# A change to a kernel

A Trainium2 kernel in raw Bass for eight cores. Each change is traced through the code before it is run; then its result is given, and at the end why.

## The inputs

From the reference program:

~~~python
kernel_name = 'mk_prb_d2_jaxref_r8_879a21'
~~~

The reference program's inputs, by name, type and shape, before any split over the cores:

~~~text
L0_attn_inputs: float32 [4, 512, 512]
L0_attn_conv_w: float32 [3, 512, 384]
L0_attn_conv_b: float32 [384]
L0_attn_wq: float32 [128, 16, 64]
L0_attn_bq: float32 [16, 64]
L0_attn_wk: float32 [128, 16, 64]
L0_attn_bk: float32 [16, 64]
L0_attn_wv: float32 [128, 16, 64]
L0_attn_bv: float32 [16, 64]
L0_attn_wo: float32 [16, 64, 128]
L0_attn_bo: float32 [128]
L0_attn_proj_w: float32 [128, 512]
L0_attn_proj_b: float32 [512]
L0_ffn_W_base: float32 [512, 512]
L0_ffn_b_base: float32 [512]
L0_ffn_W_router: float32 [8, 512]
L0_ffn_A_stack: float32 [8, 16, 512]
L0_ffn_B_stack: float32 [8, 512, 16]
L1_attn_wq: float32 [512, 512]
L1_attn_bq: float32 [512]
L1_attn_wk: float32 [512, 512]
L1_attn_bk: float32 [512]
L1_attn_wv: float32 [512, 512]
L1_attn_bv: float32 [512]
L1_attn_wl: float32 [512, 512]
L1_attn_bl: float32 [512]
L1_ffn_qweight_gu: uint32 [64, 2752]
L1_ffn_qzeros_gu: uint32 [4, 344]
L1_ffn_scales_gu: float32 [4, 2752]
L1_ffn_g_idx_gu: int32 [512]
L1_ffn_qweight_down: uint32 [172, 512]
L1_ffn_qzeros_down: uint32 [10, 64]
L1_ffn_scales_down: float32 [10, 512]
L1_ffn_g_idx_down: int32 [1376]
~~~

## The kernel

This version passes the check below. Parts that the changes do not touch are left out, as marked.

~~~python
import math
from contextlib import ExitStack
import concourse.bass as bass
from concourse import mybir
F32 = mybir.dt.float32
BF16 = mybir.dt.bfloat16
U32 = mybir.dt.uint32
U16 = mybir.dt.uint16
U8 = mybir.dt.uint8
I32 = mybir.dt.int32
ALU = mybir.AluOpType
ACT = mybir.ActivationFunctionType
AX_X = mybir.AxisListType.X
P = 128
CORES = 8
BATCH, SEQ, D = 4, 512, 512
L = BATCH * SEQ // CORES
HALVES = SEQ // L
NT = L // P
KD = D // P
EPS = 1e-5
TAPS = 3
LC = L + TAPS - 1
NTC = -(-LC // P)
W = 128
H0, DH0 = 16, 64
HG = 4
NHG = H0 // HG
NBLK = L // P
STEPS = NHG * NBLK
NPAIR = H0 * DH0 // P
NE, RANK = 8, 16
ER = NE * RANK
AR = ER + NE
LORA_SCALE = 32.0 / RANK
N_CONV = TAPS * KD * 3 * W
# ... lines 37 to 39 left out
R_WK = R_WQ + H0 * DH0
R_WV = R_WK + H0 * DH0
R_AR = R_WV + H0 * DH0
R_BASE = R_AR + KD * AR
R_WO = R_BASE + KD * D
R_PROJ = R_WO + NPAIR * W
R_B = R_PROJ + D
N_REST = R_B + D
REST_LOADS = [(R_WQ, R_WK), (R_WK, R_WV), (R_WV, R_AR), (R_AR, R_BASE), (R_BASE, R_WO), (R_WO, R_PROJ), (R_PROJ, N_REST)]
# ... lines 49 to 54 stand in the diff
HPT = P // DH1
NQ = D // P
NQK = 2 * NQ
TPG = 4
NG = P // TPG
NCH = NT
HB = NG // 2
OB = 4
OA = NG // OB
INTER = 1376
FT = -(-INTER // P)
NPACK = 8
G_GU, G_D = D // P, INTER // P
GU_COLS = 2 * FT * P
GU_ROW = GU_COLS + GU_COLS // NPACK
D_ROW = D + D // NPACK
# ... lines 71 to 73 left out
N_BF = 36
# ... lines 75 to 80 left out
def carrier_of(nc, ctx, name):
    s = ctx.enter_context(nc.semaphore(name))
# ... lines 83 to 85 left out
class Sbuf:
# ... lines 87 to 92 left out
    def small(self, name, shape, dt=F32):
        t = self(name, shape, dt, self.next)
        self.next += self.bytes_of(shape, dt)
        return t
# ... lines 97 to 99 left out
        return first
    def row(self, offset, shapes):
        made = []
        for name, shape, dt in shapes:
            made.append(self(name, shape, dt, offset))
# ... lines 105 to 122 stand in the diff
    gn = sb("gn", [P, N_INDEX])
    mx = sb("mx", [P, 3, HG])
    nmx = sb("nmx", [P, 3, HG])
    sums = sb("sums", [P, 3, HG])
    rsum = sb("rsum", [P, 3, HG])
    stats = sb("stats", [P, NTC, 6])
    mv = sb("mv", [P, NTC, 2])
    veps = sb("veps", [P, NTC])
    rstd = sb("rstd", [P, NTC])
    mhalf = sb("mhalf", [P, NTC])
    rmx = sb("rmx", [P, NT])
    rp = sb("rp", [P, NT, NE])
    rs = sb("rs", [P, NT])
# ... lines 136 to 138 left out
    wsel = sb("wsel", [P, NT, 2])
    eq = sb("eq", [P, 2, NT, NE])
    comb = sb("comb", [P, NT, NE])
    MM, SC, PT, AV, BASE = 0, 2, 4, 5, 6
    CONV = (MM, MM + 1, BASE)
    XT = SC
    carry = carrier_of(nc, ctx, "carrier")
    const_in, brow_in, ident_in, index_loaded = (sem(n) for n in "const_in brow_in ident_in index_loaded".split())
    conv_in = [sem(f"conv_in{n}") for n in range(N_CONV_LOADS)]
    rest_in = [sem(f"rest_in{n}") for n in range(len(REST_LOADS))]
    x_in = [sem(f"x_in{t}") for t in range(NTC)]
    res_in, packed_in = sem("res_in"), sem("packed_in")
    gu_in = [sem(f"gu_in{k}") for k in range(KD)]
# ... lines 152 to 158 stand in the diff
    q_full, k_full, v_full, ar_full = sem("q_full"), sem("k_full"), sem("v_full"), sem("ar_full")
    q_ready, k_even_ready, k_odd_ready, v_ready, har_ready = sem("q_ready"), sem("k_even_ready"), sem("k_odd_ready"), sem("v_ready"), sem("har_ready")
    router_exp, router_chain, comb_ready = sem("router_exp"), sem("router_chain"), sem("comb_ready")
    sc_full, mx_ready, nmx_ready, exp_done = sem("sc_full"), sem("mx_ready"), sem("nmx_ready"), sem("exp_done")
    rsum_ready, prob_ready, tr_full, probT_ready = sem("rsum_ready"), sem("prob_ready"), sem("tr_full"), sem("probT_ready")
    av_done, o_ready, wo_done = sem("av_done"), sem("o_ready"), sem("wo_done")
    hT_full, hT_ready, a_ready = sem("hT_full"), sem("hT_ready"), sem("a_ready")
    res_ready, base_full, x1_ready, st1_done = sem("res_ready"), keep["base_full"], sem("x1_ready"), keep["st1_done"]
    N_CONST = 4
    S_ROUTER = (1, 2, 3, 4, 5, 6)
# ... lines 169 to 178 stand in the diff
    def tile_rows(t):
        return min(P, LC - t * P)
    def on_sync(sp):
        for t in range(NTC):
            sp.dma_start(xin[0:tile_rows(t), t, :], x[t * P:t * P + tile_rows(t), :]).then_inc(x_in[t], 16)
        sp.dma_start(idf[:], ident).then_inc(ident_in, 16)
        sp.dma_start(w_conv[:, 0:CONV_LOAD], w_conv_in[:, 0:CONV_LOAD]).then_inc(conv_in[0], 16)
        sp.dma_start(sh[:], index_in).then_inc(index_loaded, 16)
        for n in range(1, N_CONV_LOADS):
            c = slice(n * CONV_LOAD, (n + 1) * CONV_LOAD)
            sp.dma_start(w_conv[:, c], w_conv_in[:, c]).then_inc(conv_in[n], 16)
        sp.dma_start(bf[:], bias_f).then_inc(const_in, 16)
        sp.dma_start(idb[:], ident_bf).then_inc(const_in, 16)
        sp.dma_start(neg[:], causal).then_inc(const_in, 16)
        sp.dma_start(io8[:], iota8).then_inc(const_in, 16)
        def rest(n):
            c = slice(*REST_LOADS[n])
# ... lines 196 to 235 stand in the diff
        def queries(hg):
            act.wait_ge(q_full, hg + 1)
            for hp in range(2):
                act.activation(qh[:, 2 * hg + hp, :], ps[:, mm_bank("q", hg), hp * L:(hp + 1) * L], ACT.Identity,
                               bias=bias(B_Q + 2 * hg + hp)).then_inc(q_ready, 1)
        def even_keys(hg):
            act.wait_ge(k_full, hg + 1)
            r = slice(0, DH0)
            for hp in range(2):
                act.activation(kh[r, 2 * hg + hp, 0, :], ps[r, mm_bank("k", hg), hp * L:(hp + 1) * L], ACT.Identity,
# ... lines 246 to 254 left out
        def outputs(hg):
            act.wait_ge(av_done, NBLK * (hg + 1))
# ... lines 257 to 259 left out
        for k in range(0, KD, 2):
            act.wait_ge(xt_done, k + 1)
            act.activation(xT[:, k, :], ps[:, XT + k, 0:LC], ACT.Copy).then_inc(xT_act, 1)
        act.wait_ge(const_in, 16 * N_CONST)
        for m in range(3):
            act.wait_ge(conv_full, m + 1)
            act.activation(conv[:, m, :], ps[:, CONV[m], 0:L], ACT.Identity, bias=bias(B_CONV + m)).then_inc(conv_ready, 1)
        act.wait_ge(kh_zeroed, 2)
# ... lines 268 to 270 left out
        act.activation(har[:], ps[:, mm_bank("ar"), 0:NT * AR].rearrange("p (t n) -> p t n", t=NT), ACT.Copy).then_inc(har_ready, 1)
        queries(1)
        even_keys(1)
        for s in range(STEPS + 3):
# ... lines 275 to 284 left out
            if s == STEPS:
                act.wait_ge(hT_full, 1)
                act.activation(hT[:], ps[:, mm_bank("hT"), 0:L], ACT.Copy).then_inc(hT_ready, 1)
        act.wait_ge(wo_done, 1)
        act.activation(a[:], ps[:, mm_bank("wo"), 0:L], ACT.Identity, bias=bias(B_O)).then_inc(a_ready, 1)
    def on_dve(dve):
        def norm():
# ... lines 292 to 295 left out
            for t in range(NTC):
                dve.wait_ge(st_done, NTC)
                carry(dve)
                dve.bn_aggr(mv[0:tile_rows(t), t, :], stats[0:tile_rows(t), t, :]).then_inc(st_done, 1)
            dve.wait_ge(st_done, 2 * NTC)
            dve.tensor_scalar(veps[:], mv[:, :, 1], EPS, None, ALU.add).then_inc(ve_ready, 1)
            dve.wait_ge(rstd_ready, 1)
            for t in range(NTC):
                v = xin[0:tile_rows(t), t, :]
                dve.tensor_scalar(v, v, mv[0:tile_rows(t), t, 0:1], rstd[0:tile_rows(t), t:t + 1], ALU.subtract, ALU.mult).then_inc(xn_ready, 1)
        def indices():
# ... lines 307 to 311 left out
            parts = ((slice(0, KD), G_GU), (slice(KD, KD + FT), G_D))
            for c, g in parts:
                e = dve.tensor_scalar(gn[:, c], gf[:, c], 0.0, float(g), ALU.is_lt, ALU.mult)
            step(2, e)
            step(3, dve.tensor_tensor(gf[:], gf[:], gn[:], ALU.add))
            for c, g in parts:
                e = dve.tensor_scalar(gf[:, c], gf[:, c], 0.0, float(g - 1), ALU.max, ALU.min)
            step(I_STEPS, e)
            dve.tensor_copy(idx[:], gf[:]).then_inc(index_ready, 1)
        def gu_nibbles():
# ... lines 322 to 347 stand in the diff
            for hp in range(2):
                dve.tensor_scalar(kh[r, 2 * hg + hp, 1, :], ps[r, mm_bank("k", hg), hp * L:(hp + 1) * L],
                                  bf[r, B_K + 2 * hg + hp:B_K + 2 * hg + hp + 1], None, ALU.add).then_inc(k_odd_ready, 1)
        def values(hg):
            dve.wait_ge(v_full, hg + 1)
            n = HG * DH0
            dve.tensor_copy(vh[:, :, hg * n:(hg + 1) * n], ps[:, mm_bank("v", hg), :].rearrange("p (b n) -> p b n", b=NBLK)).then_inc(v_ready, 1)
# ... lines 355 to 357 left out
        def router_shift():
            dve.wait_ge(har_ready, 1)
            chain(1, dve.tensor_reduce(rmx[:], har[:, :, ER:AR], AX_X, ALU.max))
# ... lines 361 to 389 left out
        def router_weigh():
            for t in range(NT):
                hv = har[:, t, 0:ER].rearrange("p (e r) -> p e r", e=NE)
                dve.scalar_tensor_tensor(hv, hv, LORA_SCALE, spread(comb[:, t, :], RANK), ALU.mult, ALU.mult).then_inc(comb_ready, 1)
        ROUTER = (router_shift, router_probs, router_top, router_share, router_combine, router_weigh)
        def maxes(s):
            dve.wait_ge(sc_full, s + 1)
            dve.tensor_reduce(mx[:, s % 3, :], ps[:, SC + s % 2, :].rearrange("p (h k) -> p h k", h=HG), AX_X, ALU.max).then_inc(mx_ready, 1)
# ... lines 398 to 400 left out
            dve.tensor_scalar(nmx[:, s % 3, :], mx[:, s % 3, :], -DH0 ** -0.5, None, ALU.mult).then_inc(nmx_ready, 1)
# ... lines 402 to 404 left out
                dve.wait_ge(prob_ready, s - 2)
            dve.reciprocal(rsum[:, s % 3, :], sums[:, s % 3, :]).then_inc(rsum_ready, 1)
        def probT_copy(s):
            dve.wait_ge(tr_full, s + 1)
# ... lines 409 to 425 stand in the diff
            odd_keys(hg)
            values(hg)
        for s in range(STEPS + 3):
            if s < STEPS:
                maxes(s)
            if s % NBLK == 0 and s // NBLK + AHEAD < NHG:
                odd_keys(s // NBLK + AHEAD)
            if 1 <= s <= STEPS:
                recips(s - 1)
            if 2 <= s < STEPS + 2:
                probT_copy(s - 2)
            if s % NBLK == 1 and s // NBLK + AHEAD < NHG:
# ... lines 438 to 457 stand in the diff
            for k in range(KD):
                for t in range(NTC):
                    r = tile_rows(t)
                    last = pe.transpose(ps[:, XT + k, t * P:t * P + r], xin[0:r, t, k * P:(k + 1) * P], idf[0:r, 0:r])
                last.then_inc(xt_done, 1)
        def convolution():
            for j in range(TAPS):
                for k in range(KD):
                    c = (j * KD + k) * 3 * W
# ... lines 467 to 476 left out
        def project_q(hg):
            if hg == 0:
                pe.wait_ge(conv_ready, 1)
                pe.wait_ge(rest_in[0], 16)
# ... lines 481 to 489 left out
        def project_k(hg):
            if hg == 0:
                pe.wait_ge(conv_ready, 2)
                pe.wait_ge(rest_in[1], 16)
# ... lines 494 to 501 left out
        def project_v(hg):
            pe.wait_ge(q_ready, 2 * hg + 2)
            if hg == 0:
                pe.wait_ge(conv_ready, 3)
                pe.wait_ge(rest_in[2], 16)
# ... lines 507 to 510 left out
            last.then_inc(v_full, 1)
        def tokens(t):
            return slice(1 + t * P, 1 + (t + 1) * P)
        def project_ar():
            pe.wait_ge(k_even_ready, 2)
            pe.wait_ge(k_odd_ready, 2)
            pe.wait_ge(rest_in[3], 16)
            for t in range(NT):
                for k in range(KD):
                    last = pe.matmul(ps[:, mm_bank("ar"), t * AR:(t + 1) * AR], xT[:, k, tokens(t)], w[:, R_AR + k * AR:R_AR + (k + 1) * AR],
                                     start=(k == 0), stop=(k == KD - 1))
            last.then_inc(ar_full, 1)
# ... lines 523 to 529 stand in the diff
                pe.wait_ge(q_ready, 2 * hg + 2)
                pe.wait_ge(k_even_ready, 2 * hg + 2)
                pe.wait_ge(k_odd_ready, 2 * hg + 2)
            if s >= 2:
                pe.wait_ge(exp_done, s - 1)
            bank = ps[:, SC + s % 2, :]
            pe.matmul(bank, idb[:], neg[:], start=True, stop=False, skip_group_check=True)
            for hp in range(2):
                last = pe.matmul(bank[:, hp * 2 * P:(hp + 1) * 2 * P], qh[:, 2 * hg + hp, b * P:(b + 1) * P],
                                 kh[:, 2 * hg + hp, :, b * P:(b + 1) * P], start=False, stop=(hp == 1), skip_group_check=True)
# ... lines 540 to 559 left out
        def out_proj(hg):
            pe.wait_ge(o_ready, 2 * hg + 2)
            if hg == 0:
                pe.wait_ge(v_ready, NHG)
                pe.wait_ge(rest_in[5], 16)
# ... lines 565 to 569 left out
        def adapters_turned():
            pe.wait_ge(comb_ready, NT)
            pe.wait_ge(k_even_ready, 2 * NHG)
            pe.wait_ge(k_odd_ready, 2 * NHG)
# ... lines 574 to 608 left out
        pe.wait_ge(rest_in[6], 16)
        for t in range(NT):
            pe.matmul(ps[:, BASE + t, :], hT[:, t * P:(t + 1) * P], w[:, R_B:R_B + D], start=False, stop=False, skip_group_check=True)
        out_proj(NHG - 1)
        pe.wait_ge(a_ready, 1)
        for t in range(NT):
            pe.matmul(ps[:, BASE + t, :], a[:, t * P:(t + 1) * P], w[:, R_PROJ:R_PROJ + D], start=False, stop=True, skip_group_check=True).then_inc(base_full, 1)
    return on_sync, on_pool, on_act, on_dve, on_pe
def layer1(nc, ctx, at, ps, bias_f, bv1, d_table, qk_dram, out, keep):
    x1, idf, w1, gu, d, idx, mv, w1_loaded, dpk, sh, bf = (keep[n] for n in "x1 idf w1 gu d idx mv1 w1_loaded dpk sh bf".split())
    def sem(name):
        return ctx.enter_context(nc.semaphore(name))
    sb = at.small
    NH = 4
    third = 4 * KD * D
# ... lines 624 to 640 stand in the diff
    TR, XT = SC, SC
# ... lines 642 to 649 stand in the diff
             "d_nib d_z_turned d_z_split d_sum d_made")
    s_ = {n: sem(n) for n in names.split()}
    def v_view(c):
        return vT[:, c, :].rearrange("p (d g) -> p g d", g=NG)
    def gu_tile(m, k, up):
        c = (2 * m + up) * P
        return gu[:, k, c:c + P]
# ... lines 657 to 663 stand in the diff
            sp.wait_ge(s_["lo_ready"], u + 1)
            sp.dma_start(qk_dram[u // NQ, u % NQ].rearrange("w p t -> p w t"), qk3[:, u, :, :]).then_inc(qk_out[u // NQ], 16)
            if u % NQ == NQ - 1:
                n, dst, parts = ((0, qb, QPARTS), (1, kb, KPARTS))[u // NQ]
                sp.wait_ge(qk_out[n], 16 * NQ)
                for place, part in enumerate(parts):
                    src = bass.AP(qk_dram.tensor, (n * NQ * 3 + part) * P * L, [[HPT * L, DH1], [3 * P * L, NQ], [1, HPT * L]])
                    own = dst[place:KS:len(parts), :, :].rearrange("p (u h) t -> p u (h t)", h=HPT)
                    sp.dma_start(own, src).then_inc(qk_in, 16)
        for t in range(NT):
            sp.wait_ge(s_["y_done"], t + 1)
            sp.dma_start(out[t * P:(t + 1) * P, :], x1[:, t, :]).then_inc(out_out, 16)
        sp.wait_ge(out_out, 16 * NT)
    def on_pool(pool):
        def gather(n):
            pool.indirect_dma_start(d[:, n, :], None, d_table, bass.IndirectOffsetOnAxis(idx[:, KD + n:KD + n + 1], 0)).then_inc(d_in[n], 16)
        def last_qk(u):
            pool.wait_ge(s_["mid_ready"], u + 1)
            pool.tensor_tensor(qk3[:, u, 2, :], rf[:, u % 2, :], qk3[:, u, 1, :], ALU.subtract).then_inc(s_["lo_ready"], 1)
        def v_rest(c):
            pool.wait_ge(s_["vh_ready"], c + 1)
            pool.tensor_tensor(v_view(c), v_view(c), vp3[:, c, :, 0, :], ALU.subtract).then_inc(s_["vr_ready"], 1)
        def v_last(c):
            pool.wait_ge(s_["vm_ready"], c + 1)
            pool.tensor_tensor(vp3[:, c, :, 2, :], v_view(c), vp3[:, c, :, 1, :], ALU.subtract).then_inc(s_["vl_ready"], 1)
        def normalise(c):
            pool.wait_ge(s_["rs_ready"], c + 1)
            pool.tensor_tensor(S[:, c, :, :], S[:, c, :, :], spread(rs[:, c, :], H1), ALU.mult).then_inc(s_["p_ready"], 1)
        def last_part(c):
            pool.wait_ge(s_["pm_ready"], c + 1)
            pool.tensor_tensor(pp[:, c, 2, :], T[:, c, :], pp[:, c, 1, :], ALU.subtract).then_inc(s_["pl_ready"], 1)
        def context(c):
            pool.wait_ge(s_["ct_ready"], c + 1)
            v = x1[:, c, :].rearrange("p (h d) -> p h d", d=DH1)
# ... lines 698 to 712 stand in the diff
        after = {3: (normalise, 0), 4: (normalise, 1), 5: (last_part, 0), 6: (last_part, 1), 9: (context, 0), 10: (context, 1)}
        for f, c in ((normalise, 0), (normalise, 1), (last_part, 0), (last_part, 1), (context, 0), (context, 1)):
            f(c)
    def on_act(act):
        def qk_parts(u):
            act.wait_ge(s_["qk_full"], u + 1)
            act.activation(qk3[:, u, 0, :], ps[:, MM + u % 2, 0:L], ACT.Identity, bias=bf[:, B_Q1 + u:B_Q1 + u + 1]).then_inc(s_["hi_ready"], 1)
            act.wait_ge(s_["r_ready"], u + 1)
            act.activation(qk3[:, u, 1, :], rf[:, u % 2, :], ACT.Copy).then_inc(s_["mid_ready"], 1)
        def v_first(c):
            act.wait_ge(s_["vT_ready"], c + 1)
            act.activation(vp3[:, c, :, 0, :], v_view(c), ACT.Copy).then_inc(s_["vh_ready"], 1)
        def v_mid(c):
            act.wait_ge(s_["vr_ready"], c + 1)
            act.activation(vp3[:, c, :, 1, :], v_view(c), ACT.Copy).then_inc(s_["vm_ready"], 1)
        def place_l(c):
            act.wait_ge(s_["vl_ready"], c + 1)
            act.wait_ge(s_["zeroed1"], NQK)
# ... lines 731 to 734 left out
        def exps(c):
            act.wait_ge(s_["sub_ready"], 2 * c + 2)
            v = S[:, c, :, :].rearrange("p g t -> p (g t)")
            act.activation(v, v, ACT.Exp, scale=DH1 ** -0.5).then_inc(s_["exp_ready"], 1)
        def prob_hi(c):
            act.wait_ge(s_["T_ready"], c + 1)
            act.wait_ge(s_["sc_full1"], NCH)
            act.activation(pp[:, c, 0, :], T[:, c, :], ACT.Copy).then_inc(s_["ph_ready"], 1)
        def prob_mid(c):
            act.wait_ge(s_["T_rest"], c + 1)
            act.activation(pp[:, c, 1, :], T[:, c, :], ACT.Copy).then_inc(s_["pm_ready"], 1)
        def o_copy(c):
# ... lines 747 to 749 left out
            for hf in range(2):
                act.activation(osb[:, :, 2 * hf:2 * hf + 2, :].rearrange("p a b h -> p b a h"),
                               ps[:, OUT + hf, :].rearrange("p (b a h) -> p b a h", b=2, h=H1), ACT.Copy).then_inc(s_["o_ready1"], 1)
        def gate_tanh(m):
# ... lines 754 to 756 left out
            act.activation(th[:, m % 2, :], ps[:, MM + m % 2, 0:L], ACT.Tanh, scale=0.5).then_inc(s_["th_done"], 1)
        for k in range(0, KD, 2):
            act.wait_ge(s_["xt_done1"], k + 1)
            act.activation(by_place(xT[:, k, :]), by_token(ps[:, XT + k, 0:L]), ACT.Copy).then_inc(s_["xT_act1"], 1)
        for u in range(NQK):
            qk_parts(u)
        for c in range(NCH):
# ... lines 764 to 766 left out
        for c in range(NCH):
            place_l(c)
        at = {3: ((exps, 0),), 4: ((exps, 1),), 5: ((prob_hi, 0), (prob_mid, 0)), 6: ((prob_hi, 1), (prob_mid, 1)), 7: ((o_copy, 0),), 8: ((o_copy, 1),)}
        for m in range(FT):
            if m > 0:
                gate_tanh(m)
            for f, c in at.get(m, ()):
# ... lines 774 to 783 stand in the diff
            dve.wait_ge(s_["hi_ready"], u + 1)
            if u >= 2:
                dve.wait_ge(s_["lo_ready"], u - 1)
            dve.scalar_tensor_tensor(rf[:, u % 2, :], ps[:, MM + u % 2, 0:L], bf[:, B_Q1 + u:B_Q1 + u + 1], qk3[:, u, 0, :], ALU.add, ALU.subtract).then_inc(s_["r_ready"], 1)
        def value_rows(c):
            dve.wait_ge(const_in, 16)
            dve.wait_ge(s_["v_full1"], c + 1)
            dve.tensor_tensor(yf[:, c, :], ps[:, MM + c % 2, :], bvb[:], ALU.add).then_inc(s_["y_ready"], 1)
            dve.wait_ge(s_["y_ready"], c + 1)
            dve.transpose(vT[:, c, :], yf[:, c, :]).then_inc(s_["vT_ready"], 1)
        def place_hm(c):
            dve.wait_ge(s_["vm_ready"], c + 1)
            dve.wait_ge(s_["zeroed1"], NQK)
# ... lines 797 to 800 left out
        def max_sub(c):
# ... lines 802 to 806 left out
            for hf in range(2):
# ... lines 808 to 810 left out
                dve.tensor_tensor(S[:, c, g, :], v, spread(mx[:, c, g], H1), ALU.subtract).then_inc(s_["sub_ready"], 1)
        def sums(c):
            dve.wait_ge(s_["exp_ready"], c + 1)
            dve.tensor_reduce(sm[:, c, :], S[:, c, :, :], AX_X, ALU.add).then_inc(s_["sum_ready"], 1)
            dve.wait_ge(s_["sum_ready"], c + 1)
            dve.reciprocal(rs[:, c, :], sm[:, c, :]).then_inc(s_["rs_ready"], 1)
        def turn(c):
            dve.wait_ge(s_["p_ready"], c + 1)
            dve.transpose(T[:, c, :], S[:, c, :, :].rearrange("p g t -> p (g t)")).then_inc(s_["T_ready"], 1)
        def prob_rest(c):
            dve.wait_ge(s_["ph_ready"], c + 1)
            dve.tensor_tensor(T[:, c, :], T[:, c, :], pp[:, c, 0, :], ALU.subtract).then_inc(s_["T_rest"], 1)
        def fold(c):
            dve.wait_ge(s_["otr_full"], c + 1)
            if c > 0:
                dve.wait_ge(s_["ct_ready"], c)
            for hf in range(2):
                v = ps[:, TR + hf, :].rearrange("p (n w d) -> p n d w", w=2, d=DH1)
                dve.tensor_reduce(cx[:, hf * HB:(hf + 1) * HB, :], v, AX_X, ALU.add).then_inc(s_["cx_ready"], 1)
            dve.wait_ge(s_["cx_ready"], 2 * c + 2)
# ... lines 831 to 839 stand in the diff
            dve.tensor_scalar(v, v, shift, low, ALU.logical_shift_right, ALU.bitwise_and).then_inc(s_["d_nib"], 1)
        def d_prepared():
            for n in range(FT):
                dve.wait_ge(d_in[n], 16)
            z, half = d[:, :, D:D_ROW].bitcast(U32), D // NPACK
            dve.tensor_scalar(z, z, ones, None, ALU.bitwise_xor).then_inc(s_["d_z_turned"], 1)
            dve.wait_ge(s_["d_z_turned"], 1)
            dve.wait_ge(s_["lo_ready"], NQK)
            dve.tensor_scalar(dzt[:, :, 0:half], z, low, None, ALU.bitwise_and).then_inc(s_["d_z_split"], 1)
            dve.tensor_scalar(dzt[:, :, half:2 * half], z, 4, low, ALU.logical_shift_right, ALU.bitwise_and).then_inc(s_["d_z_split"], 1)
# ... lines 850 to 852 left out
            dve.tensor_tensor(v, v, dzt[:].rearrange("p n c -> p (n c)").bitcast(U16), ALU.add).then_inc(s_["d_sum"], 1)
        def d_scaled(n):
            dve.wait_ge(s_["d_sum"], 1)
            v = d[:, n, 0:D]
            dve.scalar_tensor_tensor(v, dpk[:, n, :].bitcast(U8), 16.0, v, ALU.subtract, ALU.mult).then_inc(s_["d_made"], 1)
        def gated(m):
            b = m % 2
            dve.wait_ge(s_["th_done"], m + 1)
            dve.scalar_tensor_tensor(gs[:, b, :], th[:, b, :], 1.0, ps[:, MM + b, 0:L], ALU.add, ALU.mult).then_inc(s_["gs_done"], 1)
            dve.wait_ge(s_["gs_done"], m + 1)
            if m >= NH:
                dve.wait_ge(s_["down_done"], m - NH + 1)
            dve.tensor_tensor(by_token(h[:, m % NH, :]), by_place(gs[:, b, :]), by_place(ps[:, MM + b, L:2 * L]), ALU.mult).then_inc(s_["h_ready"], 1)
        norm()
        for k in range(1, KD, 2):
# ... lines 868 to 876 stand in the diff
        gated(0)
        for c in range(NCH):
            place_hm(c)
        d_scaled(0)
        before = {3: ((max_sub, 0),), 4: ((sums, 0), (max_sub, 1)), 5: ((turn, 0), (sums, 1), (prob_rest, 0)), 6: ((turn, 1), (prob_rest, 1))}
        after = {8: ((fold, 0),), 9: ((fold, 1),)}
        for m in range(FT):
            if m > 0:
                gated(m)
            for f, c in before.get(m, ()):
                f(c)
            if m + 1 < FT:
                d_scaled(m + 1)
# ... lines 890 to 896 stand in the diff
    def on_pe(pe):
        def transposes_in():
            pe.wait_ge(s_["xn_ready1"], NT)
            for k in range(KD):
                for t in range(NT):
                    last = pe.transpose(ps[:, XT + k, t * P:(t + 1) * P], xn[:, t, k * P:(k + 1) * P], idf[:])
                last.then_inc(s_["xt_done1"], 1)
        def project_qk(u):
            if u % NQ == 0:
                pe.wait_ge(w1_loaded[u // NQ], 16)
            if u >= 2:
                pe.wait_ge(s_["r_ready"], u - 1)
            for k in range(KD):
                if u == 0:
                    pe.wait_ge(s_["xT_act1"], k // 2 + 1)
                    pe.wait_ge(s_["xT_dve1"], (k + 1) // 2)
# ... lines 913 to 915 left out
        def project_v(c):
            pe.wait_ge(w1_loaded[2], 16)
            pe.wait_ge(s_["r_ready"], NQK - 1 + c)
# ... lines 919 to 947 left out
        def transposes_out(c):
            pe.wait_ge(s_["o_ready1"], 2 * c + 2)
            if c == 0:
                pe.wait_ge(s_["sub_ready"], 2 * NCH)
# ... lines 952 to 956 left out
        def gate_up(m):
            if m == 0:
                pe.wait_ge(keep["gu_made"], 2 * KD)
# ... lines 960 to 963 left out
            for up in range(2):
                for k in range(KD):
                    last = pe.matmul(ps[:, MM + m % 2, up * L:(up + 1) * L], gu_tile(m, k, up), xT[:, k, :], start=(k == 0), stop=(k == KD - 1))
            last.then_inc(s_["gu_full"], 1)
        def down(n):
            pe.wait_ge(s_["h_ready"], n + 1)
# ... lines 970 to 976 stand in the diff
        for c in range(NCH):
            project_v(c)
        for m in range(FT):
            gate_up(m)
# ... lines 981 to 988 left out
        for n in range(FT - LAG, FT):
            down(n)
    return on_sync, on_pool, on_act, on_dve, on_pe
def block_kernel(nc, x, w_conv_in, w_rest_in, bias_f, proj_b, base_b, w1_in, bv1, gu_packed_in, gu_table, d_packed_in, d_table, index_in,
                 ident, ident_bf, causal, iota8, out):
    qk_dram = nc.dram_tensor("qk_dram", [2, NQ, 3, P, L], BF16, kind="Internal").ap()
    with ExitStack() as ctx:
# ... lines 996 to 1014 stand in the diff
            def _(sp):
                first_layer[0](sp)
                second_layer[0](sp)
            @block.gpsimd
# ... lines 1019 to 1049 left out
def kernel(**inputs):
# ... lines 1051 to 1076 left out
    gu_table = np.concatenate([padded(a["L1_ffn_scales_gu"], 1)[:, cols], words(gu_zeros).view(np.float32)], 1)
# ... lines 1078 to 1080 left out
    d_table = np.concatenate([a["L1_ffn_scales_down"][:, order], a["L1_ffn_qzeros_down"].view(np.float32)], 1)
# ... lines 1082 to 1092 left out
    cores = [{"x": np.ascontiguousarray(x[b, h * L:h * L + LC]), **shared} for b in range(BATCH) for h in range(HALVES)]
# ... lines 1094 to 1099 left out
~~~

## The check

Each version is built for the chip and then run in the instruction-level simulator with its race detector on. The run must end, and the outputs must be finite and agree with the reference within bounds. A version can fail by a data race, a semaphore race, a deadlock, NaN or inf, wrong values, a read of memory that it has not written, or a refusal by the build. The simulator fills memory that was never written with NaN and refuses most reads of bytes that still belong to an earlier tile.

## Change 1, to the kernel above

~~~diff
--- before.py
+++ after.py
@@ -49,6 +49,7 @@
 H1, DH1 = 32, 16
 N_W1 = 3 * KD * D
 STAGE = 92 * 1024
+KEYS_AT = 32768 + 4096 + 4096 + 16384
 QPARTS = (0, 0, 0, 1, 1, 2)
 KPARTS = (0, 1, 2, 0, 1, 0)
 KS = len(QPARTS) * DH1
@@ -105,18 +106,17 @@
             offset += self.bytes_of(shape, dt)
         return made
 def layer0(nc, ctx, at, ps, x, w_conv_in, w_rest_in, bias_f, proj_b, base_b, ident, ident_bf, causal, iota8,
-           w1_in, gu_packed_in, d_packed_in, gu_table, index_in, keep):
+           w1_in, gu_packed_in, d_packed_in, gu_table, d_table, index_in, keep):
     x1, idf, w_conv, xin, w1, gu, idx, w1_loaded, w, dpk, sh, bf = (keep[n] for n in "x1 idf w_conv xin w1 gu idx w1_loaded w_rest dpk sh bf".split())
     def sem(name):
         return ctx.enter_context(nc.semaphore(name))
     sb = at.small
-    pk = at("pk", [P, KD, GU_COLS // 4], U32, at.stage)
-    zt = at("zt", [P, 2, GU_COLS // 4], U32, at.stage + 4 * KD * GU_COLS // 4)
-    xT, conv, kh, prob, probT, qh, vh, o, a, har, hT, brow, brow2, neg = at.row(at.stage + 6 * 4 * GU_COLS // 4, (
+    pk, zt = at.row(at.stage + KEYS_AT, (("pk", [P, KD, GU_COLS // 4], U32), ("zt", [P, 2, GU_COLS // 4], U32)))
+    xT, conv, kh, prob, probT, qh, vh, a, har, hT, brow = at.row(at.stage, (
         ("xT", [P, KD, LC], F32), ("conv", [P, 3, L], F32), ("kh", [P, NPAIR, 2, L], F32), ("prob", [P, 3, HG * P], F32),
-        ("probT", [P, 2, HG * P], F32), ("qh", [P, NPAIR, L], F32), ("vh", [P, NBLK, H0 * DH0], F32), ("o", [P, NPAIR, L], F32), ("a", [P, L], F32),
-        ("har", [P, NT, AR], F32), ("hT", [P, L], F32), ("brow", [P, D], F32), ("brow2", [P, D], F32),
-        ("neg", [P, HG * P], BF16)))
+        ("probT", [P, 2, HG * P], F32), ("qh", [P, NPAIR, L], F32), ("vh", [P, NBLK, H0 * DH0], F32), ("a", [P, L], F32),
+        ("har", [P, NT, AR], F32), ("hT", [P, L], F32), ("brow", [P, D], F32)))
+    o, brow2, neg = at.row(at.stage + KEYS_AT + 6 * GU_COLS, (("o", [P, NPAIR, L], F32), ("brow2", [P, D], F32), ("neg", [P, HG * P], BF16)))
     idb = sb("idb", [P, P], BF16)
     io8 = sb("io8", [P, NT * NE])
     gf = sb("gf", [P, N_INDEX])
@@ -152,7 +152,7 @@
     zeroed, kh_zeroed, mhalf_set, brow_ready = sem("zeroed"), sem("kh_zeroed"), sem("mhalf_set"), sem("brow_ready")
     index_chain, index_ready, gu_nib, gu_z_turned, gu_z_split, gu_sum = (
         sem(n) for n in "index_chain index_ready gu_nib gu_z_turned gu_z_split gu_sum".split())
-    gu_made = keep["gu_made"]
+    gu_made, base_read = keep["gu_made"], sem("base_read")
     st_done, ve_ready, rstd_ready, xn_ready = sem("st_done"), sem("ve_ready"), sem("rstd_ready"), sem("xn_ready")
     xt_done, xT_act, xT_dve = sem("xt_done"), sem("xT_act"), sem("xT_dve")
     conv_full, conv_ready = sem("conv_full"), sem("conv_ready")
@@ -169,10 +169,38 @@
     R_STEPS = 13
     S_BASE = (5, 7)
     I_STEPS = 4
-    S_PREPARED = {0: 1, 3: 2, 6: 3}
-    S_SCALED = {1: (1, 0), 2: (1, 1), 4: (2, 0), 5: (2, 1), 7: (3, 0), 8: (3, 1)}
+    S_NIBBLES = 1
+    S_PREPARED = {2: 0, 4: 1, 6: 2}
+    S_SCALED = {2: (0, 0), 3: (0, 1), 4: (1, 0), 5: (1, 1), 6: (2, 0), 7: (2, 1)}
+    GATHER_AFTER = (2, 3, 4, 4)
+    S_RESIDUAL = 4
+    D_FIRST = 4 * R_AR // (4 * D_ROW)
+    D_SECOND = 4 * R_WO // (4 * D_ROW)
     AHEAD = 2
     gi, shift_gu, low, ones = sh[:, 0:N_INDEX], *(sh[:, n:n + 1].bitcast(U32) for n in (C_SHIFT, C_LOW, C_ONES))
+    def gu_turned(dve, k):
+        z = gu[:, k, GU_COLS:GU_ROW].bitcast(U32)
+        dve.wait_ge(gu_in[k], 16)
+        dve.tensor_scalar(z, z, ones, None, ALU.bitwise_xor).then_inc(gu_z_turned, 1)
+    def gu_split(dve, k):
+        zv = gu[:, k, GU_COLS:GU_ROW].bitcast(U32).rearrange("p (b n) -> p b n", b=2 * FT)
+        halves = zt[:, k % 2, :].rearrange("p (b h n) -> p b h n", b=2 * FT, h=2)
+        dve.wait_ge(gu_z_turned, k + 1)
+        if k >= 2:
+            dve.wait_ge(gu_sum, k - 1)
+        dve.tensor_scalar(halves[:, :, 0, :], zv, low, None, ALU.bitwise_and).then_inc(gu_z_split, 1)
+        dve.tensor_scalar(halves[:, :, 1, :], zv, 4, low, ALU.logical_shift_right, ALU.bitwise_and).then_inc(gu_z_split, 1)
+    def gu_summed(dve, k):
+        dve.wait_ge(gu_nib, k + 1)
+        dve.wait_ge(gu_z_split, 2 * k + 2)
+        v = pk[:, k, :].bitcast(U16)
+        dve.tensor_tensor(v, v, zt[:, k % 2, :].bitcast(U16), ALU.add).then_inc(gu_sum, 1)
+    def gu_scaled(dve, k, half):
+        c = slice(half * GU_COLS // 2, (half + 1) * GU_COLS // 2)
+        dve.wait_ge(gu_sum, k + 1)
+        v = gu[:, k, c]
+        dve.scalar_tensor_tensor(v, pk[:, k, :].bitcast(U8)[:, c], 16.0, v, ALU.subtract, ALU.mult).then_inc(gu_made, 1)
+    keep["gu_steps"] = (gu_turned, gu_split, gu_summed, gu_scaled)
     def mm_bank(use, hg=0):
         n = {"q": 3 * hg + (hg > 0), "k": 3 * hg + 1 + (hg > 0), "v": 3 * hg + 2 + (hg > 0), "ar": 3, "hT": 3 * NHG + 1, "wo": 3 * NHG + 2}[use]
         return MM + n % 2
@@ -196,40 +224,52 @@
             sp.dma_start(w[:, c], w_rest_in[:, c]).then_inc(rest_in[n], 16)
         for n in range(3):
             rest(n)
-        sp.dma_start(pk[:].rearrange("p k c -> p (k c)"), gu_packed_in).then_inc(packed_in, 16)
         rest(3)
         rest(4)
         rest(5)
         rest(6)
-        sp.dma_start(brow[:], bass.AP(proj_b.tensor, 0, [[0, P], [1, D]])).then_inc(brow_in, 16)
-        sp.dma_start(brow2[:], bass.AP(base_b.tensor, 0, [[0, P], [1, D]])).then_inc(brow_in, 16)
-        sp.dma_start(x1[:], x[1:1 + L, :].rearrange("(t p) d -> p t d", p=P)).then_inc(res_in, 16)
-        sp.dma_start(dpk[:].rearrange("p n c -> p (n c)"), d_packed_in).then_inc(keep["dpk_in"], 16)
+        sp.dma_start(pk[:].rearrange("p k c -> p (k c)"), gu_packed_in).then_inc(packed_in, 16)
         sp.wait_ge(conv_full, 3)
         for n in range(3):
             c = slice(n * KD * D, (n + 1) * KD * D)
             sp.dma_start(w1[:, c], w1_in[:, c]).then_inc(w1_loaded[n], 16)
+        sp.dma_start(x1[:], x[1:1 + L, :].rearrange("(t p) d -> p t d", p=P)).then_inc(res_in, 16)
+        sp.dma_start(brow[:], bass.AP(proj_b.tensor, 0, [[0, P], [1, D]])).then_inc(brow_in, 16)
+        sp.dma_start(brow2[:], bass.AP(base_b.tensor, 0, [[0, P], [1, D]])).then_inc(brow_in, 16)
+        sp.dma_start(dpk[:].rearrange("p n c -> p (n c)"), d_packed_in).then_inc(keep["dpk_in"], 16)
     def on_pool(pool):
         def gather(k):
             pool.indirect_dma_start(gu[:, k, :], None, gu_table, bass.IndirectOffsetOnAxis(idx[:, k:k + 1], 0)).then_inc(gu_in[k], 16)
         pool.memset(mv[:], 0.0).then_inc(zeroed, 1)
         pool.memset(mhalf[:], -0.5).then_inc(mhalf_set, 1)
         pool.wait_ge(mhalf_set, 1)
+        for half in range(2):
+            pool.memset(kh[half * DH0:(half + 1) * DH0, :, 1 - half, :], 0.0).then_inc(kh_zeroed, 1)
+            pool.wait_ge(kh_zeroed, half + 1)
         pool.wait_ge(ve_ready, 1)
         pool.tensor_tensor(rstd[:], veps[:], mhalf[:], ALU.pow).then_inc(rstd_ready, 1)
         pool.wait_ge(index_ready, 1)
         for k in range(KD):
+            pool.wait_ge(rest_in[GATHER_AFTER[k]], 16)
             gather(k)
-        pool.wait_ge(brow_in, 32)
-        pool.tensor_tensor(brow[:], brow[:], brow2[:], ALU.add).then_inc(brow_ready, 1)
-        pool.wait_ge(brow_ready, 1)
-        pool.wait_ge(res_in, 16)
-        for t in range(NT):
-            pool.tensor_tensor(x1[:, t, :], x1[:, t, :], brow[:], ALU.add).then_inc(res_ready, 1)
         for s in range(STEPS):
             pool.wait_ge(rsum_ready, s + 1)
             pv = prob[:, s % 3, :].rearrange("p (h k) -> p h k", h=HG)
             pool.tensor_tensor(pv, pv, spread(rsum[:, s % 3, :], P), ALU.mult).then_inc(prob_ready, 1)
+            if s == S_RESIDUAL:
+                pool.wait_ge(brow_in, 32)
+                pool.tensor_tensor(brow[:], brow[:], brow2[:], ALU.add).then_inc(brow_ready, 1)
+                pool.wait_ge(brow_ready, 1)
+                pool.wait_ge(res_in, 16)
+            if S_RESIDUAL <= s < S_RESIDUAL + NT:
+                t = s - S_RESIDUAL
+                pool.tensor_tensor(x1[:, t, :], x1[:, t, :], brow[:], ALU.add).then_inc(res_ready, 1)
+        pool.wait_ge(v_full, NHG)
+        for n in range(D_FIRST):
+            pool.indirect_dma_start(keep["d"][:, n, :], None, d_table, bass.IndirectOffsetOnAxis(idx[:, KD + n:KD + n + 1], 0)).then_inc(keep["d_in"][n], 16)
+        pool.wait_ge(base_read, 1)
+        for n in range(D_FIRST, D_SECOND):
+            pool.indirect_dma_start(keep["d"][:, n, :], None, d_table, bass.IndirectOffsetOnAxis(idx[:, KD + n:KD + n + 1], 0)).then_inc(keep["d_in"][n], 16)
     def on_act(act):
         def bias(col, r=slice(0, P)):
             return bf[r, col:col + 1]
@@ -322,26 +362,6 @@
             dve.wait_ge(packed_in, 16)
             for k in range(KD):
                 dve.tensor_scalar(pk[:, k, :], pk[:, k, :], shift_gu, low, ALU.logical_shift_right, ALU.bitwise_and).then_inc(gu_nib, 1)
-        def gu_prepared(k):
-            z = gu[:, k, GU_COLS:GU_ROW].bitcast(U32)
-            zv = z.rearrange("p (b n) -> p b n", b=2 * FT)
-            halves = zt[:, k % 2, :].rearrange("p (b h n) -> p b h n", b=2 * FT, h=2)
-            dve.wait_ge(gu_in[k], 16)
-            dve.tensor_scalar(z, z, ones, None, ALU.bitwise_xor).then_inc(gu_z_turned, 1)
-            dve.wait_ge(gu_z_turned, k + 1)
-            if k >= 2:
-                dve.wait_ge(gu_sum, k - 1)
-            dve.tensor_scalar(halves[:, :, 0, :], zv, low, None, ALU.bitwise_and).then_inc(gu_z_split, 1)
-            dve.tensor_scalar(halves[:, :, 1, :], zv, 4, low, ALU.logical_shift_right, ALU.bitwise_and).then_inc(gu_z_split, 1)
-            dve.wait_ge(gu_nib, k + 1)
-            dve.wait_ge(gu_z_split, 2 * k + 2)
-            v = pk[:, k, :].bitcast(U16)
-            dve.tensor_tensor(v, v, zt[:, k % 2, :].bitcast(U16), ALU.add).then_inc(gu_sum, 1)
-        def gu_scaled(k, half):
-            c = slice(half * GU_COLS // 2, (half + 1) * GU_COLS // 2)
-            dve.wait_ge(gu_sum, k + 1)
-            v = gu[:, k, c]
-            dve.scalar_tensor_tensor(v, pk[:, k, :].bitcast(U8)[:, c], 16.0, v, ALU.subtract, ALU.mult).then_inc(gu_made, 1)
         def odd_keys(hg):
             dve.wait_ge(k_full, hg + 1)
             r = slice(DH0, P)
@@ -409,17 +429,11 @@
             if s >= 2:
                 dve.wait_ge(av_done, s - 1)
             dve.tensor_copy(probT[:, s % 2, :], ps[:, PT, :]).then_inc(probT_ready, 1)
-        for half in range(2):
-            dve.memset(kh[half * DH0:(half + 1) * DH0, :, 1 - half, :], 0.0).then_inc(kh_zeroed, 1)
         norm()
         for k in range(1, KD, 2):
             dve.wait_ge(xt_done, k + 1)
             dve.tensor_copy(xT[:, k, :], ps[:, XT + k, 0:LC]).then_inc(xT_dve, 1)
         indices()
-        gu_nibbles()
-        gu_prepared(0)
-        gu_scaled(0, 0)
-        gu_scaled(0, 1)
         dve.wait_ge(const_in, 16 * N_CONST)
         dve.wait_ge(kh_zeroed, 2)
         for hg in range(AHEAD):
@@ -438,20 +452,25 @@
                 values(s // NBLK + AHEAD)
             if s in S_ROUTER:
                 ROUTER[S_ROUTER.index(s)]()
+            if s == S_NIBBLES:
+                gu_nibbles()
             if s in S_PREPARED:
-                gu_prepared(S_PREPARED[s])
+                gu_turned(dve, S_PREPARED[s])
+                gu_split(dve, S_PREPARED[s])
+                gu_summed(dve, S_PREPARED[s])
             if s in S_SCALED:
-                gu_scaled(*S_SCALED[s])
+                gu_scaled(dve, *S_SCALED[s])
         for t in range(NT):
             dve.wait_ge(base_full, t + 1)
             dve.wait_ge(res_ready, NT)
             dve.tensor_tensor(x1[:, t, :], ps[:, BASE + t, :], x1[:, t, :], ALU.add).then_inc(x1_ready, 1)
             dve.wait_ge(x1_ready, t + 1)
             dve.bn_stats(keep["stats1"][:, t, :], x1[:, t, :]).then_inc(st1_done, 1)
-        for t in range(NT):
-            dve.wait_ge(st1_done, NT)
+            dve.wait_ge(st1_done, 2 * t + 1)
             carry(dve)
             dve.bn_aggr(keep["mv1"][:, t, :], keep["stats1"][:, t, :]).then_inc(st1_done, 1)
+            dve.wait_ge(st1_done, 2 * t + 2)
+            dve.tensor_scalar(keep["veps1"][:, t:t + 1], keep["mv1"][:, t, 1:2], EPS, None, ALU.add).then_inc(keep["ve1_ready"], 1)
     def on_pe(pe):
         def transposes_in():
             pe.wait_ge(xn_ready, NTC)
@@ -523,7 +542,9 @@
         def base(t):
             pe.wait_ge(rest_in[4], 16)
             for k in range(KD):
-                pe.matmul(ps[:, BASE + t, :], xT[:, k, tokens(t)], w[:, R_BASE + k * D:R_BASE + (k + 1) * D], start=(k == 0), stop=False, skip_group_check=True)
+                last = pe.matmul(ps[:, BASE + t, :], xT[:, k, tokens(t)], w[:, R_BASE + k * D:R_BASE + (k + 1) * D], start=(k == 0), stop=False, skip_group_check=True)
+            if t == NT - 1:
+                last.then_inc(base_read, 1)
         def scores(s):
             hg, b = s // NBLK, s % NBLK
             if b == 0:
@@ -624,17 +645,17 @@
     yf, vT = at.row(at.w1, (("yf", [P, NCH, D], F32), ("vT", [P, NCH, D], F32)))
     S, = at.row(at.w1 + third, (("S", [P, NCH, NG, H1], F32),))
     th, gs, h = at.row(at.w1 + 2 * third, (("th", [P, 2, L], F32), ("gs", [P, 2, L], F32), ("h", [P, NH, L], F32)))
-    vb, xT, xn, vp3, qb, kb, qk3 = at.row(at.stage, (
+    vb, xT, xn, qb, kb, vp3, qk3 = at.row(at.stage, (
         ("vb", [P, NCH, NG, 2, TPG, 2, DH1], BF16), ("xT1", [P, KD, L], F32), ("xn1", [P, NT, D], F32),
-        ("vp3", [P, NCH, NG, 3, DH1], BF16), ("qb", [KS, H1, L], BF16), ("kb", [KS, H1, L], BF16), ("qk3", [P, NQK, 3, L], BF16)))
-    spread_at = at.stage + 32768 + 4096 + 4096 + 6144
-    pp, osb = at.row(spread_at, (("pp", [P, NCH, 3, NG * H1], BF16), ("osb", [P, OA, OB, H1], F32)))
-    T, cx, ct = at.row(spread_at + 2 * 16384, (("T", [P, NCH, NG * H1], F32), ("cx", [P, OA * TPG, DH1], F32), ("ct", [P, NCH // 2, DH1, H1], F32)))
+        ("qb", [KS, H1, L], BF16), ("kb", [KS, H1, L], BF16), ("vp3", [P, NCH, NG, 3, DH1], BF16), ("qk3", [P, NQK, 3, L], BF16)))
+    pp, osb = at.row(at.stage + KEYS_AT - 16384, (("pp", [P, NCH, 3, NG * H1], BF16), ("osb", [P, OA, OB, H1], F32)))
+    T, cx, ct = at.row(at.stage + KEYS_AT + 16384 + 6144, (
+        ("T", [P, NCH, NG * H1], F32), ("cx", [P, OA * TPG, DH1], F32), ("ct", [P, NCH // 2, DH1, H1], F32)))
     dzt = at("dzt", [P, FT, D // 4], U32, at.rest + 4 * FT * D_ROW)
     rf = at("rf", [P, 2, L], F32, at.rest + 4 * FT * D_ROW)
     bvb = at("bvb", [P, D], F32, at.stage + STAGE - 4 * D)
     mx, sm, rs = at.row(at.stage + 32768 + 4096, (("mx1", [P, NCH, NG], F32), ("sm1", [P, NCH, NG], F32), ("rs1", [P, NCH, NG], F32)))
-    veps = sb("veps1", [P, NT])
+    veps = keep["veps1"]
     rstd = sb("rstd1", [P, NT])
     mhalf = sb("mhalf1", [P, NT])
     MM, ACC, SC, OUT = 0, 2, 4, 6
@@ -642,8 +663,8 @@
     carry = carrier_of(nc, ctx, "carrier1")
     const_in, qk_in, out_out = sem("const1_in"), sem("qk_in"), sem("out_out")
     qk_out = [sem("q_out"), sem("k_out")]
-    d_in = [sem(f"d_in{n}") for n in range(FT)]
-    names = ("mhalf_set1 zeroed1 ve_ready1 rstd_ready1 xn_ready1 xt_done1 xT_act1 xT_dve1 "
+    d_in = keep["d_in"]
+    names = ("mhalf_set1 zeroed1 rstd_ready1 xn_ready1 xt_done1 xT_act1 xT_dve1 "
              "qk_full v_full1 hi_ready r_ready mid_ready lo_ready y_ready sc_full1 mx_ready1 sub_ready exp_ready "
              "vT_ready vh_ready vr_ready vm_ready vl_ready v_hm_placed v_l_placed sum_ready rs_ready p_ready T_ready ph_ready T_rest pm_ready pl_ready "
              "av_done1 o_ready1 otr_full cx_ready ct_ready x1c_ready gu_full th_done gs_done h_ready down_done y_done "
@@ -657,7 +678,7 @@
     shift, low, ones = (sh[:, n:n + 1].bitcast(U32) for n in (C_SHIFT, C_LOW, C_ONES))
     M_SCORES, M_WEIGHTED, M_TURNED = (3, 4), (7, 8), (8, 9)
     LAG = 3
-    N_EARLY = 3
+    D_SECOND = 4 * R_WO // (4 * D_ROW)
     def on_sync(sp):
         sp.dma_start(bvb[:], bass.AP(bv1.tensor, 0, [[0, P], [1, D]])).then_inc(const_in, 16)
         for u in range(NQK):
@@ -698,15 +719,16 @@
             pool.tensor_tensor(v, v, ct[:, 0, :, :].rearrange("p d h -> p h d"), ALU.add).then_inc(s_["x1c_ready"], 1)
         pool.memset(mhalf[:], -0.5).then_inc(s_["mhalf_set1"], 1)
         pool.wait_ge(s_["mhalf_set1"], 1)
-        pool.wait_ge(s_["ve_ready1"], 1)
-        pool.tensor_tensor(rstd[:], veps[:], mhalf[:], ALU.pow).then_inc(s_["rstd_ready1"], 1)
+        for t in range(NT):
+            pool.wait_ge(keep["ve1_ready"], t + 1)
+            pool.tensor_tensor(rstd[:, t:t + 1], veps[:, t:t + 1], mhalf[:, t:t + 1], ALU.pow).then_inc(s_["rstd_ready1"], 1)
         pool.wait_ge(keep["base_full"], NT)
-        for n in range(N_EARLY):
+        for n in range(D_SECOND, FT):
             gather(n)
         for u in range(NQK):
             last_qk(u)
-            if u + N_EARLY < FT:
-                gather(u + N_EARLY)
+            g = slice(u % NQ * (NG // NQ), (u % NQ + 1) * (NG // NQ))
+            pool.memset(vb[:, u // NQ, g].rearrange("p g n q w d -> p (g n q w d)").bitcast(U32), 0).then_inc(s_["zeroed1"], 1)
         for c in range(NCH):
             v_rest(c)
             v_last(c)
@@ -774,10 +796,8 @@
                 f(c)
     def on_dve(dve):
         def norm():
-            dve.wait_ge(keep["st1_done"], 2 * NT)
-            dve.tensor_scalar(veps[:], mv[:, :, 1], EPS, None, ALU.add).then_inc(s_["ve_ready1"], 1)
-            dve.wait_ge(s_["rstd_ready1"], 1)
             for t in range(NT):
+                dve.wait_ge(s_["rstd_ready1"], t + 1)
                 dve.tensor_scalar(xn[:, t, :].rearrange("p (b r) -> p b r", b=NPACK), x1[:, t, :].rearrange("p (r b) -> p b r", b=NPACK),
                                   mv[:, t, 0:1], rstd[:, t:t + 1], ALU.subtract, ALU.mult).then_inc(s_["xn_ready1"], 1)
         def rest(u):
@@ -831,9 +851,6 @@
             if c > 0:
                 dve.wait_ge(s_["x1c_ready"], c)
             dve.transpose(ct[:, 0, :, :].rearrange("p d h -> p (d h)"), cx[:].rearrange("p n d -> p d n")).then_inc(s_["ct_ready"], 1)
-        def vb_zero(u):
-            g = slice(u % NQ * (NG // NQ), (u % NQ + 1) * (NG // NQ))
-            dve.memset(vb[:, u // NQ, g].rearrange("p g n q w d -> p (g n q w d)").bitcast(U32), 0).then_inc(s_["zeroed1"], 1)
         def d_nibbles():
             dve.wait_ge(keep["dpk_in"], 16)
             v = dpk[:].rearrange("p n c -> p (n c)")
@@ -868,9 +885,13 @@
             dve.wait_ge(s_["xt_done1"], k + 1)
             dve.tensor_copy(by_place(xT[:, k, :]), by_token(ps[:, XT + k, 0:L])).then_inc(s_["xT_dve1"], 1)
         d_nibbles()
+        turned, split, summed, scaled = keep["gu_steps"]
+        k = KD - 1
+        between = {1: ((turned, (k,)), (split, (k,))), 2: ((summed, (k,)),), 3: ((scaled, (k, 0)),), 5: ((scaled, (k, 1)),)}
         for u in range(NQK):
             rest(u)
-            vb_zero(u)
+            for f, a in between.get(u, ()):
+                f(dve, *a)
         for c in range(NCH):
             value_rows(c)
         d_prepared()
@@ -890,7 +911,7 @@
             for f, c in after.get(m, ()):
                 f(c)
         for t in range(NT):
-            dve.wait_ge(s_["down_done"], FT)
+            dve.wait_ge(s_["down_done"], FT + t)
             dve.wait_ge(s_["x1c_ready"], NCH)
             v = x1[:, t, :].rearrange("p (i b) -> p b i", b=2)
             dve.scalar_tensor_tensor(v, ps[:, ACC + t, :].rearrange("p (b i) -> p b i", b=2), 0.5, v, ALU.mult, ALU.add).then_inc(s_["y_done"], 1)
@@ -970,7 +991,8 @@
             pe.wait_ge(s_["d_made"], n + 1)
             for t in range(NT):
                 last = pe.matmul(ps[:, ACC + t, :], h[:, n % NH, t * P:(t + 1) * P], d[:, n, 0:D], start=(n == 0), stop=(n == FT - 1), skip_group_check=True)
-            last.then_inc(s_["down_done"], 1)
+                if t == NT - 1 or n == FT - 1:
+                    last.then_inc(s_["down_done"], 1)
         transposes_in()
         for u in range(NQK):
             project_qk(u)
@@ -996,19 +1018,20 @@
         at = Sbuf(nc)
         keep = {"x1": at.small("x1", [P, NT, D]), "idf": at.small("idf", [P, P]), "gu": at.small("gu", [P, KD, GU_ROW]),
                 "idx": at.small("idx", [P, N_INDEX], U32), "sh": at.small("sh", [P, N_CONTROL], I32),
-                "stats1": at.small("stats1", [P, NT, 6]), "mv1": at.small("mv1", [P, NT, 2]), "dpk": at.small("dpk", [P, FT, D // 4], U32), "bf": at.small("bf", [P, N_BF])}
+                "stats1": at.small("stats1", [P, NT, 6]), "mv1": at.small("mv1", [P, NT, 2]), "veps1": at.small("veps1", [P, NT]), "dpk": at.small("dpk", [P, FT, D // 4], U32), "bf": at.small("bf", [P, N_BF])}
         at.w1 = at.room(4 * N_W1)
         keep["w_conv"], keep["xin"] = at.row(at.w1, (("w_conv", [P, N_CONV], F32), ("xin", [P, NTC, D], F32)))
         keep["w1"] = at("w1", [P, N_W1], F32, at.w1)
         at.rest = at.room(max(4 * N_REST, 4 * FT * (D_ROW + D // 4)))
         keep["w_rest"], keep["d"] = at("w_rest", [P, N_REST], F32, at.rest), at("d", [P, FT, D_ROW], F32, at.rest)
         at.stage = at.room(STAGE)
+        keep["d_in"] = [ctx.enter_context(nc.semaphore(f"d_in{n}")) for n in range(FT)]
         keep["w1_loaded"] = [ctx.enter_context(nc.semaphore(f"w1_loaded{n}")) for n in range(3)]
-        for n in ("gu_made", "dpk_in", "base_full", "st1_done"):
+        for n in ("gu_made", "dpk_in", "base_full", "st1_done", "ve1_ready"):
             keep[n] = ctx.enter_context(nc.semaphore(n))
         ps = ctx.enter_context(nc.psum_tensor("ps", [P, 8, 512], F32))
         first_layer = layer0(nc, ctx, at, ps, x, w_conv_in, w_rest_in, bias_f, proj_b, base_b, ident, ident_bf, causal, iota8,
-                             w1_in, gu_packed_in, d_packed_in, gu_table, index_in, keep)
+                             w1_in, gu_packed_in, d_packed_in, gu_table, d_table, index_in, keep)
         second_layer = layer1(nc, ctx, at, ps, bias_f, bv1, d_table, qk_dram, out, keep)
         with nc.Block() as block:
             @block.sync
~~~

### Trace

1. The diff, in order.
 - Constants: `KEYS_AT`.
 - layer0 layout: `pk`, `zt`, `o`, `brow2`, `neg` move; the rest of the row starts at `at.stage`.
 - `base_read` and new schedule tables; the gu steps become functions in `keep["gu_steps"]`.
 - Sync: `pk` later, `x1`/`brow`/`brow2` after the w1 loads.
 - Pool: kh memsets, gathers gated by `rest_in`, residual inside the step loop, early `d` gathers.
 - DVE: gu work from s=1; `st1_done` interleaved; `ve1_ready`.
 - PE: `base` increments `base_read`.
 - layer1: `qb`, `kb`, `vp3`, `pp`, `osb` move; `d_in`, `veps1` come from keep; vb zeroing goes to Pool; gu tile 3 finishes in DVE's u loop; `down_done` gains one increment.

2. Layer0 layout, relative to `at.stage`. FT = 11, so GU_COLS = 2816. The first row: xT 4128, conv 7200, kh 23584, prob 29728, probT 33824, qh 42016, vh 50208, a 51232, har 52320, hT 53344, brow 55392. KEYS_AT = 57344, above that. pk takes 57344..68608 and zt 68608..74240; 6 * 2816 = 16896 agrees with 74240 for `o`. Then o to 82432, brow2 to 84480, neg to 85504. bvb is at 92160, and its unguarded DMA touches no layer0 tensor. Disjoint.

3. Layer1 layout. vb 0..32768, xT1 to 36864, xn1 to 40960, qb to 57344, kb to 73728, vp3 to 79872, qk3 to 92160. pp and osb at 40960: 12288 + 4096 end at 57344, inside qb. T, cx, ct at 79872 end at 92160, inside qk3. All fit STAGE = 94208. pp is written after `act.wait_ge(s_["sc_full1"], NCH)`, when PE is finished with qb. T follows p_ready, which stems from the scores, hence from qk_in and the qk3 stores.

4. Does layer1 overwrite gu data still in use? Tile 3 uses pk[:, 3] at 65792..68608 and zt[:, 1] at 71424..74240, under kb and the first 512 bytes of vp3. `between` runs turned/split at u=1, summed at u=2, scaled at u=3 and 5. kb is written only after qk_out[1] reaches 64, which needs lo_ready 8, thus mid_ready 8, thus r_ready 8, incremented by rest(7). That comes behind scaled(3, 1) on DVE, and the PSUM page of the Trainium skill gives VectorE a strict FIFO queue. vp3 is written by `v_first` after vT_ready, later still. Closed.

5. gu counts. Layer0 prepares k = 0, 1, 2 at s = 2, 4, 6; halves are scaled at s = 2..7, giving gu_made 6. Layer1 adds 2, making the 8 that gate_up(0) waits for. split(2) waits gu_sum 1; split(3) waits gu_sum 2 and gu_z_turned 4: reachable. nibbles at s=1 supplies gu_nib 4 after packed_in. The pk load is issued before the conv_full wait, so it cannot depend on DVE.

6. Early d gathers. D_ROW = 576. R_WQ's definition is left out; the load table starts `w_rest` there, so offset 0 is taken. R_AR = 3072, so D_FIRST = 5 and tiles 0..4 end at 2880. R_WO = 5664, so D_SECOND = 9 and tiles 5..8 end at 5184. Could PE still read those words? The first batch waits v_full 4, the end of project_v(3). `mm_bank` numbers q, k, v in that order (10, 11, 12 for hg 3), so the last q and k reads precede it; the PE call order itself is in left-out lines. The second waits base_read, incremented by the last matmul of base(1). Tile 5 also covers AR words; project_ar is numbered 3, before hg 1, and base runs at steps 5 and 7. The skill's TensorE page says matmuls complete in program order. PE waited for those rest_in loads too, so loads and gathers are ordered.

7. Remaining gathers. Layer1 takes n = 9, 10 after base_full NT; words 5184..6336 include WO, whose reads precede base_full. Each d_in[n] gets one 16, and d_prepared waits for all eleven. idx was written before index_ready, on which Pool waited.

8. Pool cycles in layer0? kh memsets depend on nothing; both halves are awaited, and ACT and DVE wait kh_zeroed 2. rstd is released before index_ready is awaited, and DVE's indices follow norm. rest_in[2..4] are issued by sync with no wait ahead. At s=4, brow_in 32 and res_in 16 come from sync after conv_full 3, long met by then. t = s - 4 gives 0, 1, so res_ready reaches 2. No cycle.

9. Statistics. t=0: st1_done 1 after bn_stats, 2 after bn_aggr; t=1: 3 and 4. The waits 2t+1 and 2t+2 match, all increments coming from DVE. Each veps1 column raises ve1_ready; Pool answers with rstd_ready1 t+1, and `norm` waits for that per column. The removed st1_done 2*NT wait is covered because bn_aggr was awaited before veps1. The body of `carry` is not shown; its call count is unchanged.

10. vb zeroing. Pool has waited base_full 2, so PE finished with xT, conv, kh, prob and probT. The memsets raise zeroed1 to 8; place_hm and place_l wait NQK. The U32 view of a whole contiguous slice on SBUF is legal for GpSimd. DVE's rest(u) needs lo_ready u-1, issued before the corresponding memset: no cycle.

11. Other reuse. qb covers brow, read by Pool ahead of lo_ready. qk3 covers o, brow2 and neg: PE's reads precede qk_full by queue order, and brow2's read reaches it through res_ready, x1_ready and xn_ready1. xn1 over qh comes after DVE's base_full 2.

12. down_done: n = 0..9 give 10, n = 10 gives 11 and 12. DVE waits 11 then 12; gated waits at most 7. For t=0 DVE reads bank 2 while PE writes bank 3, different banks. x1 stores still follow y_done.

13. The riskiest new access is the d gather into live weight storage, closed by `pool.wait_ge(v_full, NHG)` and `pool.wait_ge(base_read, 1)`; next is kb over pk and zt, closed by rest(7)'s place behind gu_scaled. No fault was found; what remains is PE call order and `carry` in left-out lines. The forecast is a pass.

Verdict before the run: it passes the check (chance of passing: 85 in 100).

### Result

The version passed the check. It also gave the right result on a Trainium2 chip.

## Why change 1 passed

A near version failed with a data race:

~~~text
RaceCondition: Serialization hazard (Pool instruction with Q7 core 4 writing SBUF partitions 64-79 then Pool instruction with Q7 core 0 writing SBUF partitions 64-79): the earlier instruction is Pool instruction #6 and engine Pool is only synchronized with Pool instructions through #4 when the current instruction issues; two Q7 cores both reading, or both writing, the same 16 SBUF partitions at the same time can corrupt data and hang the Pool engine (seen on trn2 hardware). Make the Pool engine wait for the earlier instruction's completion before it issues the current one.
Earlier instruction:
[cut]
~~~

From that version to this one (the hunks that bear on the fault; 3 others are left out):

~~~diff
--- before.py
+++ after.py
@@ -243,7 +243,8 @@
         pool.memset(mv[:], 0.0).then_inc(zeroed, 1)
         pool.memset(mhalf[:], -0.5).then_inc(mhalf_set, 1)
+        pool.wait_ge(mhalf_set, 1)
         for half in range(2):
             pool.memset(kh[half * DH0:(half + 1) * DH0, :, 1 - half, :], 0.0).then_inc(kh_zeroed, 1)
-        pool.wait_ge(mhalf_set, 1)
+            pool.wait_ge(kh_zeroed, half + 1)
         pool.wait_ge(ve_ready, 1)
         pool.tensor_tensor(rstd[:], veps[:], mhalf[:], ALU.pow).then_inc(rstd_ready, 1)
~~~

The easiest place to break is the `kh` zeroing moved from DVE to Pool. The rule comes from the message: two Q7 cores must not both write the same 16 partitions at once. The GPSIMD page supplies the mechanism, since consecutive Pool instructions are no barrier between cores; its stated case is a read after another core's write.

`mv`, `mhalf` and `rstd` span all 128 partitions, so core 4 has 64-79. The `half == 1` memset starts at `DH0` = 64, so its core 0 has 64-79. The `half == 0` memset starts at 0 and keeps the usual map.

The near version placed both `kh` memsets before `pool.wait_ge(mhalf_set, 1)`. Its message has core 4 writing, then core 0 writing, with #6 outside what Pool had waited for. The later write is the `half == 1` memset, the only printed Pool instruction whose core 0 has 64-79. The earlier is one of the two full-height memsets before it, likely that of `mhalf`; the named operands are cut.

Here the `mhalf_set` wait precedes the loop. The opposite pair, `half == 1` and then the `rstd` write with core 4, is closed by `pool.wait_ge(kh_zeroed, half + 1)` reaching 2. The kernel before the change zeroed `kh` on DVE, so no Q7 core was involved.

The trace in hindsight. The forecast was right. Step 8 came nearest the deciding place with "both halves are awaited", but used it only to exclude a cycle. It never asked which Q7 core writes partitions 64-79, so the near version's hazard went unexamined.

The byte layouts of steps 2 and 3, the nine early gathers of step 6 and the twelve `down_done` increments of step 12 recount correctly. Step 6 rested on left-out lines for `R_WQ` and the PE call order, and step 9 on the body of `carry`. The simulator pass settles those for ordering and the check; the correct chip result was reported separately.

To carry over. When a memset over partitions that start at 64 moves to Pool beside full-height Pool instructions, map each instruction's Q7 cores from its start partition and look for a completion wait both before and after it.
